# A change to a kernel

A Trainium2 kernel in raw Bass. Each change is traced through the code before it is run; then its result is given, and at the end why.

## The inputs

From the reference program:

~~~python
kernel_name = 'mk_conv_preact_d4_conv_nhwc64_99d737'
~~~

The reference program's inputs, by name, type and shape:

~~~text
x: float32 [4, 128, 64, 64]
L0_conv_W_in: float32 [256, 64]
L0_conv_conv_w: float32 [128, 4]
L0_conv_conv_b: float32 [128]
L0_conv_W_x: float32 [36, 128]
L0_conv_W_dt: float32 [128, 4]
L0_conv_b_dt: float32 [128]
L0_conv_A_log: float32 [128, 16]
L0_conv_Dp: float32 [128]
L0_conv_W_out: float32 [64, 128]
L1_conv_W_in: float32 [256, 64]
L1_conv_conv_w: float32 [128, 4]
L1_conv_conv_b: float32 [128]
L1_conv_W_x: float32 [36, 128]
L1_conv_W_dt: float32 [128, 4]
L1_conv_b_dt: float32 [128]
L1_conv_A_log: float32 [128, 16]
L1_conv_Dp: float32 [128]
L1_conv_W_out: float32 [64, 128]
L2_conv_conv_w: float32 [16, 128]
L2_conv_W1: float32 [3456, 3456]
L2_conv_b1: float32 [3456]
L2_conv_W2: float32 [3456, 3328]
L2_conv_b2: float32 [3328]
L2_conv_out_w: float32 [128, 13]
~~~

## The kernel

This version passes the check below. Parts that the changes do not touch are left out, as marked.

~~~python
import concourse.bass as bass
from concourse import mybir
from contextlib import ExitStack
fp32 = mybir.dt.float32
fp32r = mybir.dt.float32r
fp16 = mybir.dt.float16
bf16 = mybir.dt.bfloat16
ALU = mybir.AluOpType
ACT = mybir.ActivationFunctionType
AX = mybir.AxisListType
EXP_LN_TABLES = "natural_log_exp_and_others"
P = 128
B, T, N, F = 4, 128, 64, 64
PIX = N * F
G = F // 2
D = 128
S = 16
# ... lines 18 to 20 left out
def wait(eng, sem, value):
    if isinstance(value, int) and value <= 0:
        return
    eng.wait_ge(sem, value)
# ... lines 25 to 53 left out
    def __init__(self, nc, sem, tag, X, C, scale_g, bias_g, stats, temps, mean_ps, var_ps, first=0):
# ... lines 55 to 279 left out
def prepare(nc, sem, ins, X, C, Ms, norm, s_x):
    with Memory(nc, "start") as m:
# ... lines 282 to 304 left out
        with nc.Block() as block:
# ... lines 306 to 313 left out
            def _(pool):
# ... lines 315 to 320 left out
                for part in range(2):
                    if part:
                        pool.wait_ge(s_done, part + 1)
                    nc.gpsimd.affine_select(out=rows, in_=rows, compare_op=ALU.not_equal, fill=1.0,
                                            base=-BLOCK * part, pattern=[[-1, S], [0, P]],
# ... lines 326 to 351 left out
            def _(dve):
# ... lines 353 to 363 left out
                def copy_turned(i):
# ... lines 365 to 369 left out
                    for part in range(4):
                        c_from = x_at + R + part // 2 * S
                        nc.vector.tensor_copy(M["w_bc"][:, part * 2 * S:part * 2 * S + S],
                                              turn_ps[i][:, c_from:c_from + S])
                        nc.vector.tensor_copy(M["w_bc"][:, part * 2 * S + S:(part + 1) * 2 * S],
# ... lines 375 to 421 left out
PER_IMAGE = N // CHUNK_N
# ... lines 423 to 443 left out
STAT_UNITS = (2, 6, 7, 10, 13, 14, 15, 16)
def stat_at(c, s):
# ... lines 446 to 449 left out
    j, slot = divmod((c - PER_IMAGE - 1) * len(STAT_UNITS) + STAT_UNITS.index(s), 2 * G)
    return (j + B, slot) if j < B else None
def mamba_layers(nc, sem, tag, X, C, Ms, norm, s_x):
    c_dram = nc.dram_tensor(f"{tag}_c_rows", (2, BLOCK, TOK), fp32, kind="Internal").ap()
    with Memory(nc, tag) as m:
# ... lines 455 to 665 left out
        def act_unit(act, c, par, s):
            unit = c * S + s
            if s == 0:
                wait(act, s_dt, c + 1)
                if is_first(c):
# ... lines 671 to 740 left out
        def is_first(c):
            return c == 0
# ... lines 743 to 760 left out
        def behind(c, par, s, lag):
            if s >= lag:
                return c, par, s - lag
            return None if is_first(c) else (c - 1, 1 - par, S + s - lag)
# ... lines 765 to 770 left out
        def pe_unit(pe, c, par, s, prep):
# ... lines 772 to 777 left out
            if s == OUT_AT and not is_first(c):
# ... lines 779 to 781 left out
        def act_both(act, c, par, s, prep):
# ... lines 783 to 786 left out
            if s == ADD_AT and not is_first(c):
                act_add(act, c - 1)
        def dve_unit(dve, c, par, s, prep):
            dve_drive(dve, c, par, s)
            if s == GATE_AT and not is_first(c):
# ... lines 792 to 808 left out
        with nc.Block() as block:
# ... lines 810 to 844 left out
            def _(pool):
                nc.gpsimd.memset(zero[:, :], 0.0).then_inc(s_edge, 1)
                for slot in range(DECAYS):
                    nc.gpsimd.memset(decay[:, slot, :].rearrange("p (q t) -> p q t", t=T)[:, :, 0:1],
# ... lines 849 to 869 left out
def top_blocks(nc, sem, tag, X, C, W, scale_g, bias_g):
    rec_dram = nc.dram_tensor(f"{tag}_rec", (3, 2, ROWS, WCOLS), bf16, kind="Internal").ap()
    with Memory(nc, tag) as m:
# ... lines 873 to 876 left out
        def slot(i):
# ... lines 878 to 882 left out
        def load_tile(sp, i):
# ... lines 884 to 887 left out
            sp.dma_start(slot(i)[:, 0:hi - lo], W[w][k * P:(k + 1) * P, lo:hi],
                         max_dma_last_dim=8192).then_inc(s_ring[i % (2 * WSLOTS)], 16)
        with Memory(nc, tag + "a") as a:
# ... lines 891 to 948 left out
            with nc.Block() as block:
# ... lines 950 to 1092 left out
                def _(pe):
                    ident = C["ident"]
                    def turn(i):
                        wait(pe, s_flat, i + 1)
                        wait(pe, s_xtc, i - 1)
                        for part in range(4):
                            last = nc.tensor.transpose(xt_ps[i % 2][:, part * P:(part + 1) * P],
                                                       flat[:, i % FLAT, part * P:(part + 1) * P], ident[:, :])
# ... lines 1101 to 1145 left out
        with Memory(nc, tag + "b") as b_:
# ... lines 1147 to 1190 left out
            with nc.Block() as block:
                @block.sync
                def _(sp):
# ... lines 1194 to 1198 left out
                    for part, ready in ((0, s_high), (1, s_mid), (2, s_low)):
                        sp.wait_ge(ready, len(pieces(OUT)))
                        for c, width in ((0, WCOLS), (1, OUT - WCOLS)):
                            sp.dma_start(rec_dram[part, c, :, 0:width],
                                         rec[part][c * ROWS:(c + 1) * ROWS, 0:width]).then_inc(s_kept[part], 16)
                    load_grid(sp, 0)
                @block.tensor
                def _(pe):
                    def product(first, lhs, width):
# ... lines 1208 to 1215 left out
                        for k in range(KT):
# ... lines 1217 to 1219 left out
                            for i, c, at, n in spans:
                                last = nc.tensor.matmul(acc[i][lanes[c], 0:n], lhs(k),
                                                        slot(first + 2 * k + c)[:, i * BANK:i * BANK + n],
# ... lines 1223 to 1352 left out
def small_attentions(nc, sem, tag, C, scales, kept):
    DEPTH = 4
# ... lines 1355 to 1367 left out
    with Memory(nc, tag) as m:
# ... lines 1369 to 1393 left out
        s_el = sem(f"{tag}_exp_low")
        s_et = [sem(f"{tag}_exp_turned{i}") for i in range(DEPTH)]
# ... lines 1396 to 1408 left out
        def wait_slot(eng, r):
            if r >= DEPTH:
                wait(eng, s_et[r % DEPTH], 16 * (r // DEPTH))
# ... lines 1412 to 1437 left out
        def pe_values(pe, r):
# ... lines 1439 to 1443 left out
            wait(pe, s_et[r % DEPTH], 16 * (r // DEPTH + 1))
# ... lines 1445 to 1470 left out
        def pool_low(pool, r):
# ... lines 1472 to 1475 left out
            nc.gpsimd.tensor_tensor(ehl[:, at, n:2 * n], s_sb[:, at, 0:n], ehl[:, at, 0:n], ALU.subtract).then_inc(s_el, 1)
        def dve_scores(dve, r):
            j = tiles[r][0]
            wait(dve, s_el, r - DEPTH + 1)
# ... lines 1480 to 1504 left out
            w = N // scale
            view = result[:, b, :].rearrange("p (y x) -> p y x", x=w + 2)
            rows = P // w
            wait(dve, s_ot, r + 1)
            nc.vector.tensor_copy(view[:, 1 + i * rows:1 + (i + 1) * rows, 1:w + 1],
                                  t_ps[:, 0:P].rearrange("p (y x) -> p y x", x=w)).then_inc(s_x, 1)
        def dve_edges(dve, j):
            scale, _, _, result, b = images[j]
            w = N // scale
            view = result[:, b, :].rearrange("p (y x) -> p y x", x=w + 2)
            wait(dve, s_x, tiles_before[j + 1])
            for to, at in ((0, 1), (w + 1, w)):
                nc.vector.tensor_copy(view[:, 1:w + 1, to], view[:, 1:w + 1, at]).then_inc(s_side, 1)
            dve.wait_ge(s_side, 2 * j + 2)
            for to, at in ((0, 1), (w + 1, w)):
                nc.vector.tensor_copy(view[:, to, :], view[:, at, :]).then_inc(s_edge, 1)
        with nc.Block() as block_:
            @block_.sync
            def _(sp):
                def keep(j):
                    scale, _, _, result, b = images[j]
                    wait(sp, s_edge, 2 * j + 2)
                    sp.dma_start(kept[scale][:, b, :], result[:, b, :]).then_inc(s_kept, 16)
                for r in range(T_):
                    j, i = tiles[r]
                    n, at = images[j][1], r % DEPTH
                    if i == 0:
                        wait(sp, s_xl, blocks_before[j + 1])
                        wait(sp, s_pv, tiles_before[max(j - 1, 0)])
                        sp.dma_start_transpose(vt[:, j % 2, 0:n // P, 0:P], xl[:, j % IMAGES, 0:n]).then_inc(s_vt[j % 2], 16)
                        sp.dma_start_transpose(vt[:, j % 2, 0:n // P, P:2 * P], xh[:, j % IMAGES, 0:n]).then_inc(s_vt[j % 2], 16)
                    wait(sp, s_pv, r - DEPTH + 1)
                    wait(sp, s_eh, r + 1)
                    wait(sp, s_el, r + 1)
                    sp.dma_start_transpose(etl[:, at, 0:2 * n // P, :], ehl[:, at, 0:2 * n]).then_inc(s_et[at], 16)
                for j in range(J):
                    keep(j)
                sp.wait_ge(s_kept, 16 * J)
            @block_.tensor
            def _(pe):
                for r in range(T_ + TURN):
                    if tile_at(r):
                        pe_scores(pe, r)
                    if tile_at(r - VALUES):
                        pe_values(pe, r - VALUES)
                    if tile_at(r - TURN):
                        pe_turn(pe, r - TURN)
            @block_.scalar
            def _(act):
                act.preload_act_table_set(EXP_LN_TABLES)
                for r in range(T_ + TURN):
                    if tile_at(r - 1):
                        act_exp(act, r - 1)
                    if tile_at(r - NORMALISE):
                        act_low(act, r - NORMALISE)
            @block_.vector
            def _(dve):
                nc.vector.memset(vt[:, :, :, 2 * P:2 * P + 1], 1.0).then_inc(s_one, 1)
                stage(dve, 0)
                for r in range(T_ + TURN):
                    if tile_at(r - NORMALISE):
                        dve_inverse(dve, r - NORMALISE)
                    if tile_at(r):
                        dve_scores(dve, r)
                        dve_shift(dve, r)
                    if tile_at(r - NORMALISE):
                        dve_out(dve, r - NORMALISE)
                    if tile_at(r - TURN):
                        dve_update(dve, r - TURN)
                    if tile_at(r) and tiles[r][1] == 0 and tiles[r][0] + 1 < J:
                        stage(dve, tiles[r][0] + 1)
                    if tile_at(r - TURN) and (r - TURN == T_ - 1 or tiles[r - TURN + 1][1] == 0):
                        dve_edges(dve, tiles[r - TURN][0])
            @block_.gpsimd
            def _(pool):
                for r in range(T_ + TURN):
                    if tile_at(r - 1):
                        pool_low(pool, r - 1)
def attention(nc, sem, tag, C, n, small, full, small_out):
    W = min(BANK, n)
# ... lines 1585 to 1591 stand in the diff
    EXN = n // EXPW
    SLOTS = min(4, 2 * NB)
    G4 = MT // NB
    V = 2 * P + 16
    LEAD = min(4, QT)
    with Memory(nc, tag) as m:
        if full:
            X, scale_g, bias_g, kept = full
            xn = m.sb("xn", [P, W])
            W2, W4 = N // 2 + 2, N // 4 + 2
            small2 = m.sb("small2", [P, 6, W2])
            small4 = m.sb("small4", [P, 4, W4])
        xh = m.sb("xh", [P, 2, n], fp16)
        xl = m.sb("xl", [P, 2, n], fp16)
        vt = m.sb("vt", [P, MT, V], fp16)
        s_sb = m.sb("s_sb", [P, 2, n])
        eh = m.sb("eh", [P, PARTS, KEYS], fp16)
        el = m.sb("el", [P, PARTS, KEYS], fp16)
        et = m.sb("et", [P, 2, 2 * PARTS, PMT, P], fp16)
        tile_max = m.sb("tile_max", [P, 2, NB])
        row_max = m.sb("row_max", [P, 1])
        shift = m.sb("shift", [P, 2])
        inv = m.sb("inv", [P, 2])
        low = m.sb("low", [P, 2, P])
        out = m.sb("out", [P, 2, P])
        s_ps = [m.ps(f"s_ps{i}", [P, BANK]) for i in range(SLOTS)]
        o_ps = [m.ps(f"o_ps{i}", [P, BANK]) for i in range(2)]
        t_ps = m.ps("t_ps", [P, BANK])
        if full:
            band_ps = m.ps("band_ps", [P, BANK])
            tall2 = band_ps[:, 0:8 * W2].rearrange("p (y s x) -> p y s x", s=2, x=W2)
            tall4 = band_ps[:, 8 * W2:8 * (W2 + W4)].rearrange("p (y s x) -> p y s x", s=4, x=W4)
        s_one = sem(f"{tag}_ones_set")
        s_mul = sem(f"{tag}_x_scaled")
        s_xn = sem(f"{tag}_x_normed")
        s_xh = sem(f"{tag}_x_high")
        s_xl = sem(f"{tag}_x_low")
        s_vt = [sem(f"{tag}_values_turned{i}") for i in range(PARTS)]
        s_s = sem(f"{tag}_scores")
        s_copy = sem(f"{tag}_scores_copied")
        s_rmax = sem(f"{tag}_row_max")
        s_neg = sem(f"{tag}_shift_ready")
# ... lines 1634 to 1640 stand in the diff
        s_out = sem(f"{tag}_normalised")
        s_ot = sem(f"{tag}_output_turned")
        s_x = sem(f"{tag}_x_updated")
        s_small = sem(f"{tag}_small_loaded")
        s_part2 = sem(f"{tag}_half_size_rows_begun")
        s_tall2 = sem(f"{tag}_half_size_rows")
        s_part4 = sem(f"{tag}_quarter_size_rows_begun")
        s_tall4 = sem(f"{tag}_quarter_size_rows")
        s_mid2 = sem(f"{tag}_half_size_middle_added")
        s_side2 = sem(f"{tag}_half_size_sides_added")
        s_mid4 = sem(f"{tag}_quarter_size_middle_added")
        s_band = sem(f"{tag}_band_added")
        BLOCKS = n // W
        def stage(dve, b, blk):
            cols = slice(blk * W, (blk + 1) * W)
            count = b * BLOCKS + blk
            if b >= 2:
                wait(dve, s_s, (b - 1) * QT * NB)
                for part in range(PARTS):
                    wait(dve, s_vt[part], 32 * (b - 1))
            if full:
                rows = W // F
                src = X[:, b * PIX + blk * W:b * PIX + (blk + 1) * W].rearrange("p (h g e) -> p h g e", h=rows, e=2)
                x = xn[:, :]
                dst = x.rearrange("p (h g e) -> p h g e", h=rows, e=2)
                per = lambda t: t[:, b * G:(b + 1) * G].unsqueeze(1).unsqueeze(3).to_broadcast([P, rows, G, 2])
                wait(dve, s_xl, count)
                nc.vector.tensor_tensor(dst, src, per(scale_g), ALU.mult).then_inc(s_mul, 1)
                dve.wait_ge(s_mul, count + 1)
                nc.vector.tensor_tensor(dst, dst, per(bias_g), ALU.add).then_inc(s_xn, 1)
                dve.wait_ge(s_xn, count + 1)
            else:
                x = small[:, b, cols]
            nc.vector.tensor_copy(xh[:, b % 2, cols], x).then_inc(s_xh, 1)
# ... lines 1675 to 1683 stand in the diff
            if kb == 0:
                wait(pe, s_xl, (b + 1) * BLOCKS)
            wait(pe, s_copy, step + 1 - SLOTS)
            mine = bass.ds(i * P, P)
            keys = slice(kb * W, (kb + 1) * W)
            bank = s_ps[(par * NB + kb) % SLOTS][:, 0:W]
            nc.tensor.matmul(bank, xh[:, b % 2, mine], xh[:, b % 2, keys], start=True, stop=False)
            nc.tensor.matmul(bank, xh[:, b % 2, mine], xl[:, b % 2, keys], start=False, stop=False)
            nc.tensor.matmul(bank, xl[:, b % 2, mine], xh[:, b % 2, keys], start=False, stop=True).then_inc(s_s, 1)
        def pe_values(pe, b, i, par, kb):
            r = b * QT + i
            for mt in range(kb * G4, (kb + 1) * G4):
                part, j = mt // PMT, mt % PMT
                slot = par * PARTS + part
                if mt == 0:
                    wait(pe, s_out, r - 1)
# ... lines 1700 to 1706 stand in the diff
                                                start=False, stop=False)
                if mt == MT - 1:
                    lows()
                    last = high(True)
                else:
                    high(False)
                    last = lows()
                if j == PMT - 1:
                    last.then_inc(s_pv, 1)
        def pe_turn(pe, b, i, par):
            r = b * QT + i
            wait(pe, s_out, r + 1)
            wait(pe, s_x, r)
            nc.tensor.transpose(t_ps[:, 0:P], out[:, par, :], C["ident"][:, :]).then_inc(s_ot, 1)
        def act_exp(act, b, i, par, j):
            r = b * QT + i
            part, off = j * EXPW // KEYS, j * EXPW % KEYS
# ... lines 1724 to 1730 stand in the diff
        def act_low(act, b, i, par):
            r = b * QT + i
            wait(act, s_inv, r + 1)
            wait(act, s_out, r - 1)
            nc.scalar.activation(low[:, par, :], o_ps[par][:, 0:P], ACT.Copy, scale=inv[:, par:par + 1]).then_inc(s_low, 1)
        def pool_low(pool, b, i, par, j):
            r = b * QT + i
            part, off = j * EXPW // KEYS, j * EXPW % KEYS
# ... lines 1739 to 1745 stand in the diff
            r = b * QT + i
            wait(dve, s_s, r * NB + kb + 1)
            if not is_first(b, i, 1):
                wait(dve, s_el, (r - 2) * EXN + kb * W // EXPW + 1)
            nc.vector.tensor_scalar(s_sb[:, par, kb * W:(kb + 1) * W], s_ps[(par * NB + kb) % SLOTS][:, 0:W], 0.0, None,
                                    ALU.add, ALU.max, accum_out=tile_max[:, par, kb:kb + 1]).then_inc(s_copy, 1)
        def dve_shift(dve, b, i, par):
            r = b * QT + i
            wait(dve, s_copy, (r + 1) * NB)
            wait(dve, s_neg, r)
            nc.vector.tensor_reduce(row_max[:, :], tile_max[:, par, :], axis=AX.X, op=ALU.max).then_inc(s_rmax, 1)
            wait(dve, s_rmax, r + 1)
            if not is_first(b, i, 1):
                wait(dve, s_e, (r - 1) * EXN)
            nc.vector.tensor_scalar(shift[:, par:par + 1], row_max[:, :], -1.0, SHIFT_UP, ALU.mult,
                                    ALU.add).then_inc(s_neg, 1)
        def dve_inverse(dve, b, i, par):
            r = b * QT + i
            wait(dve, s_pv, (r + 1) * PARTS)
            nc.vector.reciprocal(inv[:, par:par + 1], o_ps[par][:, 2 * P:2 * P + 1]).then_inc(s_inv, 1)
        def dve_out(dve, b, i, par):
            r = b * QT + i
            wait(dve, s_low, r + 1)
            wait(dve, s_ot, r - 1)
            nc.vector.scalar_tensor_tensor(out[:, par, :], o_ps[par][:, P:2 * P], inv[:, par:par + 1], low[:, par, :],
                                           ALU.mult, ALU.add).then_inc(s_out, 1)
        def dve_update(dve, b, i, par):
            r = b * QT + i
            wait(dve, s_ot, r + 1)
            if full:
                at = X[:, bass.ds(i * P + b * PIX, P)]
                nc.vector.tensor_tensor(at, at, t_ps[:, 0:P], ALU.add).then_inc(s_x, 1)
            else:
                w = {PIX // 4: N // 2, PIX // 16: N // 4}[n]
                rows = P // w
                to = small_out[:, b, bass.ds((i * rows + 1) * (w + 2) + 1, rows * (w + 2))]
                nc.vector.tensor_copy(to.rearrange("p (y x) -> p y x", x=w + 2)[:, :, 0:w],
                                      t_ps[:, 0:P].rearrange("p (y x) -> p y x", x=w)).then_inc(s_x, 1)
        def dve_band(dve, b, k, piece):
            g = b * (QT // 4) + k
            rows = X[:, bass.ds(k * 4 * P + b * PIX, 4 * P)]
            x2 = rows.rearrange("p (y x s) -> p y x s", x=N // 2, s=2)
            x4 = rows.rearrange("p (y x s) -> p y x s", x=N // 4, s=4)
            rows2, rows4 = (t.rearrange("p y s x -> p (y s) x") for t in (tall2, tall4))
            w2, w4 = N // 2, N // 4
            if piece == 0:
                wait(dve, s_small, 32 * g + 32)
                wait(dve, s_side2, 2 * g)
                wait(dve, s_band, 4 * g)
                for s in range(2):
                    nc.vector.tensor_scalar(tall2[:, :, s, :], small2[:, 2 * s:2 * s + 4, :], 0.25, None,
                                            ALU.mult).then_inc(s_part2, 1)
            if piece == 1:
                wait(dve, s_band, 4 * g)
                for s, share in enumerate((0.375, 0.125, 0.125, 0.375)):
                    at = s // 2 * 2
                    nc.vector.tensor_scalar(tall4[:, :, s, :], small4[:, at:at + 2, :], share, None,
                                            ALU.mult).then_inc(s_part4, 1)
            if piece == 2:
                wait(dve, s_part2, 2 * g + 2)
                for s in range(2):
                    nc.vector.scalar_tensor_tensor(tall2[:, :, s, :], small2[:, 1:5, :], 0.75, tall2[:, :, s, :],
                                                   ALU.mult, ALU.add).then_inc(s_tall2, 1)
            if piece == 3:
                wait(dve, s_part4, 4 * g + 4)
                for s, share in enumerate((0.625, 0.875, 0.875, 0.625)):
                    nc.vector.scalar_tensor_tensor(tall4[:, :, s, :], small4[:, 1:3, :], share, tall4[:, :, s, :],
                                                   ALU.mult, ALU.add).then_inc(s_tall4, 1)
            if piece == 4:
                wait(dve, s_tall2, 2 * g + 2)
                for s in range(2):
                    nc.vector.scalar_tensor_tensor(x2[:, :, :, s], rows2[:, :, 1:w2 + 1], 0.75, x2[:, :, :, s],
                                                   ALU.mult, ALU.add).then_inc(s_mid2, 1)
            if piece == 5:
                wait(dve, s_mid2, 2 * g + 2)
                for s in range(2):
                    nc.vector.scalar_tensor_tensor(x2[:, :, :, s], rows2[:, :, 2 * s:2 * s + w2], 0.25, x2[:, :, :, s],
                                                   ALU.mult, ALU.add).then_inc(s_side2, 1)
            if piece == 6:
                wait(dve, s_side2, 2 * g + 2)
# ... lines 1826 to 1836 left out
        def is_first(b, i, upto):
            return isinstance(i, int) and b * QT + i <= upto
# ... lines 1839 to 1843 left out
        INVERSE_AT, OUT_AT, TURN_AT, UPDATE_AT = 0, min(1, NB - 1), min(2, NB - 1), min(4, NB - 1)
        def pe_slot(pe, b, i, par):
            now, values, done = (behind(b, i, par, k) for k in (0, 2, 3))
            for kb in range(NB):
                if now:
                    pe_scores(pe, *now, kb)
                if values:
                    pe_values(pe, *values, kb)
                if done and kb == TURN_AT:
                    pe_turn(pe, *done)
        def act_slot(act, b, i, par):
            exps, done = (behind(b, i, par, k) for k in (1, 3))
            for j in range(EXN):
                if exps:
                    act_exp(act, *exps, j)
                if done and j == 0:
                    act_low(act, *done)
        def pool_slot(pool, b, i, par):
            exps = behind(b, i, par, 1)
            for j in range(EXN):
                if exps:
                    pool_low(pool, *exps, j)
        def dve_slot(dve, b, i, par, j=0, k=0):
            now, done = (behind(b, i, par, k) for k in (0, 3))
            for kb in range(NB):
                if done and kb == INVERSE_AT:
                    dve_inverse(dve, *done)
                if now:
                    dve_scores(dve, *now, kb)
                if now and kb == NB - 1:
                    dve_shift(dve, *now)
                if done and kb == OUT_AT:
                    dve_out(dve, *done)
                if full and b < B and (j, kb) in PIECE_AT:
                    dve_band(dve, b, k, PIECE_AT[j, kb])
                if done and kb == UPDATE_AT:
                    if full and j == 3:
                        wait(dve, s_band, 4 * (b * (QT // 4) + k + 1))
                    dve_update(dve, *done)
            if isinstance(i, int) and b + 1 < B:
                for blk in range(BLOCKS):
                    if blk * LEAD // BLOCKS == i:
                        stage(dve, b + 1, blk)
        def dve_slots(dve):
            for b in range(B):
                for i in range(LEAD):
                    dve_slot(dve, b, i, i % 2, i, 0)
                if QT > LEAD:
                    with dve.Fori(1, QT // 4) as k:
                        for j in range(4):
                            dve_slot(dve, b, 4 * k + j, j % 2, j, k)
            for i in range(3):
                dve_slot(dve, B, i, i % 2, i, 0)
        def slots(eng, slot):
            for b in range(B):
                for i in range(LEAD):
                    slot(eng, b, i, i % 2)
                if QT > LEAD:
                    with eng.Fori(LEAD // 2, QT // 2) as k:
                        slot(eng, b, 2 * k, 0)
                        slot(eng, b, 2 * k + 1, 1)
            for i in range(3):
                slot(eng, B, i, i % 2)
        with nc.Block() as block_:
            @block_.sync
            def _(sp):
                def load_small(g):
                    wait(sp, s_tall2, 2 * g)
                    wait(sp, s_tall4, 4 * g)
                    b, k = divmod(g, QT // 4)
                    for tile, scale, rows in ((small2, 2, 4), (small4, 4, 2)):
                        w = N // scale + 2
                        sp.dma_start(tile[:, :, :], kept[scale][:, b, k * rows * w:(k + 1) * rows * w + 2 * w].rearrange(
                            "p (y x) -> p y x", x=w)).then_inc(s_small, 16)
                if full:
                    load_small(0)
                for b in range(B):
                    for i in range(QT):
                        if full and i % 4 == 1 and b * QT + i + 4 <= B * QT:
                            load_small((b * QT + i) // 4 + 1)
                        r, par = b * QT + i, i % 2
                        for part in range(PARTS):
                            slot = par * PARTS + part
# ... lines 1927 to 1935 stand in the diff
                                tiles = slice(part * PMT, (part + 1) * PMT)
                                keys = slice(part * KEYS, (part + 1) * KEYS)
                                sp.dma_start_transpose(vt[:, tiles, 0:P], xl[:, b % 2, keys]).then_inc(s_vt[part], 16)
                                sp.dma_start_transpose(vt[:, tiles, P:2 * P], xh[:, b % 2, keys]).then_inc(s_vt[part], 16)
            @block_.tensor
            def _(pe):
                slots(pe, pe_slot)
            @block_.scalar
            def _(act):
                act.preload_act_table_set(EXP_LN_TABLES)
                slots(act, act_slot)
            @block_.vector
            def _(dve):
                nc.vector.memset(vt[:, :, 2 * P:2 * P + 1], 1.0).then_inc(s_one, 1)
                for blk in range(BLOCKS):
                    stage(dve, 0, blk)
                dve_slots(dve)
            @block_.gpsimd
            def _(pool):
                slots(pool, pool_slot)
def store_x(nc, sem, X, out):
    s = sem("x_stored")
    with nc.Block() as block:
        @block.sync
        def _(sp):
            for b in range(B):
                sp.dma_start(out[b].rearrange("t n f -> t (n f)"), X[:, b * PIX:(b + 1) * PIX]).then_inc(s, 16)
            sp.wait_ge(s, B * 16)
def program(nc, ins, out):
    stack = ExitStack()
    with stack:
        def sem(name):
            return stack.enter_context(nc.semaphore(name))
        def sb(name, shape, dt=fp32):
            return stack.enter_context(nc.sbuf_tensor(name, shape, dt))
        X = sb("X", [P, B * PIX])
        C = {"ident": sb("ident", [P, P]), "one": sb("one", [P, P])}
        scale_g = sb("scale_g", [P, B * G])
        bias_g = sb("bias_g", [P, B * G])
        with Memory(nc, "mamba") as m:
            C["minus"] = m.sb("minus", [P, P], fp32r)
            C["pick"] = m.sb("pick", [P, len(DVE_UNITS) * P], fp32r)
            Ms = [{"w_u": m.sb(f"w_u{i}", [P, TAPS * D]), "w_z": m.sb(f"w_z{i}", [P, D]), "w_dt": m.sb(f"w_dt{i}", [P, D]),
                   "w_bc": m.sb(f"w_bc{i}", [P, 4 * BLOCK]), "w_out": m.sb(f"w_out{i}", [P, F]),
                   "diag_Dp": m.sb(f"diag_Dp{i}", [P, D]), "A": m.sb(f"A{i}", [P, S]),
                   "conv_b": m.sb(f"conv_b{i}", [P, 1]),
                   "b_dt": m.sb(f"b_dt{i}", [P, 1])} for i in range(2)]
            norm_c = m.sb("norm_c", [P, 2 * B, 2])
            with Semaphores(nc) as sem_m:
                s_x = [sem_m(f"x_loaded_{b}") for b in range(B)]
                norm = ImageNorm(nc, sem_m, m, X, C, scale_g, bias_g, norm_c)
                prepare(nc, sem_m, ins, X, C, Ms, norm, s_x)
                mamba_layers(nc, sem_m, "mamba", X, C, Ms, norm, s_x)
        top_blocks(nc, sem, "l2", X, C, {k: ins[f"L2_conv_{k}"] for k in
                   ("conv_w", "W1", "b1", "W2", "b2", "out_w")}, scale_g, bias_g)
        attend(nc, sem, "l3", X, C, scale_g, bias_g)
        store_x(nc, sem, X, out)
def kernel(**inputs):
    import numpy as np
    import concourse.bacc as bacc
    from concourse.bass_utils import run_bass_kernel_spmd
    nc = bacc.Bacc("TRN2", target_bir_lowering=False, num_devices=1)
    arrays, ins = {}, {}
    for name, a in inputs.items():
        a = np.ascontiguousarray(a)
        arrays[f"in_{name}"] = a
        ins[name] = nc.dram_tensor(f"in_{name}", a.shape, mybir.dt.from_np(a.dtype), kind="ExternalInput").ap()
    out = nc.dram_tensor("out", (B, T, N, F), fp32, kind="ExternalOutput").ap()
    program(nc, ins, out)
    return run_bass_kernel_spmd(nc, [arrays], core_ids=[0]).results[0]["out"]
~~~

## The check

Each version is built for the chip and then run in the instruction-level simulator with its race detector on. The run must end, and the outputs must be finite and agree with the reference within bounds. A version can fail by a data race, a semaphore race, a deadlock, NaN or inf, wrong values, a read of memory that it has not written, or a refusal by the build. The simulator fills memory that was never written with NaN and refuses most reads of bytes that still belong to an earlier tile. The race detector takes semaphore waits and drains, with what follows from them, as order. Queue order serves between TensorE's matmuls and transposes, except in the row-tile case below; on another engine it does not order a compute instruction's write after an earlier compute instruction's read, whatever the distance. It also counts as data races, when nothing orders them, two engines on one PSUM bank and 32-partition quadrant, reads included; two matmuls from different row tiles of one tiling mode into one bank and quadrant; and two Pool instructions in which different Q7 cores both read or both write the same 16 partitions, the cores being counted from each operand's start partition. A wait on an engine's compute instruction covers its earlier compute instructions. Most reads of SBUF or PSUM bytes last written under another tensor's name are refused, padding included.

## Change 1, to the kernel above

~~~diff
--- before.py
+++ after.py
@@ -1585,7 +1585,7 @@
     NB = n // W
     MT = n // P
     QT = n // P
-    PARTS = min(2, NB)
+    PARTS = min(4, NB)
     KEYS = n // PARTS
     PMT = KEYS // P
     EXPW = min(2 * BANK, KEYS)
@@ -1634,7 +1634,8 @@
         s_eh = sem(f"{tag}_exp_high")
         s_e = sem(f"{tag}_exp_ready")
         s_el = sem(f"{tag}_exp_low")
-        s_et = [sem(f"{tag}_exp_turned{i}") for i in range(2 * PARTS)]
+        s_eht = [sem(f"{tag}_exp_high_turned{i}") for i in range(2 * PARTS)]
+        s_elt = [sem(f"{tag}_exp_low_turned{i}") for i in range(2 * PARTS)]
         s_pv = sem(f"{tag}_values_added")
         s_inv = sem(f"{tag}_denominator_inverse")
         s_low = sem(f"{tag}_low_values_scaled")
@@ -1675,9 +1676,9 @@
             dve.wait_ge(s_xh, count + 1)
             nc.vector.tensor_tensor(xl[:, b % 2, cols], x, xh[:, b % 2, cols], ALU.subtract).then_inc(s_xl, 1)
         def turned(r, par):
-            return 16 * (r - par) + 32
+            return 8 * (r - par) + 16
         def turned_before(r, par):
-            return 16 * (r + par)
+            return 8 * (r + par)
         def pe_scores(pe, b, i, par, kb):
             r = b * QT + i
             step = r * NB + kb
@@ -1700,7 +1701,8 @@
                     wait(pe, s_one, 1)
                 if j == 0:
                     wait(pe, s_vt[part], 32 * (b + 1))
-                    wait(pe, s_et[slot], turned(r, par))
+                    wait(pe, s_eht[slot], turned(r, par))
+                    wait(pe, s_elt[slot], turned(r, par))
                 high = lambda stop: nc.tensor.matmul(o_ps[par][:, 0:2 * P + 1], et[:, 0, slot, j, :], vt[:, mt, 0:2 * P + 1],
                                                      start=(mt == 0), stop=stop)
                 lows = lambda: nc.tensor.matmul(o_ps[par][:, P:2 * P + 1], et[:, 1, slot, j, :], vt[:, mt, P:2 * P + 1],
@@ -1724,7 +1726,7 @@
             if j == 0:
                 wait(act, s_neg, r + 1)
             if off == 0 and not is_first(b, i, 0):
-                wait(act, s_et[(1 - par) * PARTS + part], turned_before(r, par))
+                wait(act, s_eht[(1 - par) * PARTS + part], turned_before(r, par))
             src = s_sb[:, par, j * EXPW:(j + 1) * EXPW]
             nc.scalar.activation(eh[:, part, off:off + EXPW], src, ACT.Exp, bias=shift[:, par:par + 1]).then_inc(s_eh, 1)
             nc.scalar.activation(src, src, ACT.Exp, bias=shift[:, par:par + 1]).then_inc(s_e, 1)
@@ -1739,7 +1741,7 @@
             wait(pool, s_eh, r * EXN + j + 1)
             wait(pool, s_e, r * EXN + j + 1)
             if off == 0 and not is_first(b, i, 0):
-                wait(pool, s_et[(1 - par) * PARTS + part], turned_before(r, par))
+                wait(pool, s_elt[(1 - par) * PARTS + part], turned_before(r, par))
             nc.gpsimd.tensor_tensor(el[:, part, off:off + EXPW], s_sb[:, par, j * EXPW:(j + 1) * EXPW],
                                     eh[:, part, off:off + EXPW], ALU.subtract).then_inc(s_el, 1)
         def dve_scores(dve, b, i, par, kb):
@@ -1927,9 +1929,9 @@
                             ready = r * EXN + (part + 1) * EXN // PARTS
                             wait(sp, s_pv, (r - 2) * PARTS + part + 1)
                             wait(sp, s_eh, ready)
-                            sp.dma_start_transpose(et[:, 0, slot, :, :], eh[:, part, :]).then_inc(s_et[slot], 16)
+                            sp.dma_start_transpose(et[:, 0, slot, :, :], eh[:, part, :]).then_inc(s_eht[slot], 16)
                             wait(sp, s_el, ready)
-                            sp.dma_start_transpose(et[:, 1, slot, :, :], el[:, part, :]).then_inc(s_et[slot], 16)
+                            sp.dma_start_transpose(et[:, 1, slot, :, :], el[:, part, :]).then_inc(s_elt[slot], 16)
                             if i == 0:
                                 wait(sp, s_xl, (b + 1) * BLOCKS)
                                 wait(sp, s_pv, (r - 1) * PARTS + part + 1)
~~~

### Trace

1. Hunks in diff order.
 - `PARTS = min(4, NB)`: changes KEYS, PMT, EXPW, EXN and the part axis of `eh`, `el`, `et`, `s_vt`.
 - `s_et` becomes `s_eht` and `s_elt`, each with 2 * PARTS semaphores.
 - `turned` and `turned_before` are halved.
 - `pe_values` waits on both lists.
 - `act_exp` waits only on `s_eht` before it writes `eh`.
 - `pool_low` waits only on `s_elt` before it writes `el`.
 - On SP the transpose of `eh` increments `s_eht[slot]` and that of `el` increments `s_elt[slot]`.

2. Shapes. The call site in `attend` and the value of BANK are left out. With n = 4096 and BANK = 512: W = 512, NB = 8, MT = QT = 32, PARTS = 4, KEYS = 1024, PMT = 8, EXPW = 1024, EXN = 4. `eh` and `el` stay 4096 fp16 per partition. `et` is 2 * 8 * 8 * 128 elements, against 2 * 4 * 16 * 128 before, the same size. With EXN = 4 and PARTS = 4, act step j has part = j and off = 0 every time, so from row 1 on the turned wait runs on every step.

3. Semaphore supply. `s_vt` grows by 2, and 16 semaphores stand where 4 stood, so 14 more in all. The other `sem` calls are partly left out, so the total cannot be formed. The printed lines show no overrun.

4. Are the new counts right? Slot par * 4 + part is filled once per row of parity par, with +16 on each list. Row 0: 8 * 0 + 16 = 16. Row 1, par 1: 8 * 0 + 16 = 16. Row 2: 32. Row 31, par 1: 8 * 30 + 16 = 256, and it is the sixteenth odd row, 16 * 16 = 256. `turned_before` for r = 1, par 1: 8 * 2 = 16, the count after row 0. For r = 2, par 0: 16, the count after row 1. For r = 17, par 1: 144, and row 16 is the ninth even row, 9 * 16. All agree.

5. Can two increments of one list be in flight together? The next row on a slot, r + 2, passes `wait(sp, s_pv, (r - 2) * PARTS + part + 1)`, with r there being the new row, so PE has finished part `part` of row r. PE had waited for the full `s_eht` and `s_elt` counts first. No overlap, so a full count is unambiguous, as the Trainium skill's DMA page demands when it says only the full 16 means that the data landed.

6. `s_pv` and `ready`. j == PMT - 1 falls at mt = 7, 15, 23, 31, four increments a row, which matches `(r + 1) * PARTS` in `dve_inverse`. `ready = r * 4 + (part + 1)`: row 0 part 0 gives 1, row 0 part 3 gives 4, row 1 part 0 gives 5. The exp and low steps are counted 4 per row, so these fit.

7. Values. `s_vt[part]` gets 32 per image and part, PE waits for `32 * (b + 1)`, and `stage` loops over all PARTS. The slices `part * PMT` cover tiles 0-7, 8-15, 16-23, 24-31. Both transposes remain on SP, one stream, so no second transposing stream appears.

8. Who uses `el`? Pool writes `el[:, part, :]` for row r after `s_elt` of row r - 1, which the transpose of `el` raises once it has completed. That is the only printed reader of `el`, so Pool's wait is enough.

9. Who uses `eh`? There are two readers per row: the SP transpose into `et[:, 0, slot]`, and Pool's `tensor_tensor(el..., s_sb..., eh[:, part, ...], ALU.subtract)`. Formerly Act waited for both transposes on `s_et`. The low transpose is issued after `wait(sp, s_el, ready)`, so that wait also covered Pool's read of `eh`. Now Act waits only for the high transpose. Is Pool's read of row r - 1 still ordered before Act's write of row r?

10. First trip: r = 1, part 0. Act waits `s_neg >= 2` and `s_eht[0] >= 16`, then writes `eh[:, 0, 0:1024]`. The high transpose of row 0 part 0 is issued after `s_eh >= 1`; its `s_pv` value is (0 - 2) * 4 + 1, negative, so no wait is emitted. `s_el >= 1` comes on SP only after that DMA is issued. So `s_eht[0] = 16` says nothing about Pool's subtraction of row 0, step 0.

11. Can `s_neg >= 2` carry it? `dve_shift` of row 1 needs `s_copy >= 16`. `dve_scores` of row 1 skips its `s_el` wait, since `is_first(b, i, 1)` holds. The `s_e` wait there is skipped as well. PE's scores depend on `s_xl` and `s_copy`, and no row of values has begun in slots 0 and 1. No path passes through Pool.

12. Middle trip: r = 10, part 2. `s_eht` of row 9 part 2 follows SP's wait on `s_el` for row 9 part 1, one part short. DVE's scores of row 10 at kb = 7 wait for `s_el >= 8 * 4 + 3 + 1 = 36`, which is rows 0 to 8 only. PE in slot 10 holds values of row 8. `act_low` in that region serves rows 7 and 8, whose `s_inv` goes back to `s_pv` of those rows. Pool's step for row 9 part 2, the 39th (9 * 4 + 3), is covered by none of them.

13. Does the Act stream supply it? Act's own waits are `s_neg`, `s_eht`, `s_inv` and `s_out`; none names `s_el` or `s_elt`. Pool itself waits on `s_eh` and `s_e`, which orders Act before Pool and not the reverse. The write after read on `eh` is open on nearly every row and part.

14. Other places. `s_sb` is still held by `s_el` in `dve_scores`, since row r uses the buffer of row r - 2. SP cannot block Act in a circle: the high transpose waits on `s_eh` of the same row and `s_pv` of row r - 2, both earlier work. `et` reuse is held by `s_pv`.

15. Weighing. The counts, slots and shapes agree, and no cycle of waits appears. The one fault is Act's write of `eh[:, part, :]` against Pool's read of the same bytes from the row before, from r = 1 on. In practice Pool may often finish early, but the detector judges order by waits, and no wait gives it. The forecast is a data race between ScalarE and Pool on `eh`.

Verdict before the run: it fails with a data race (chance of passing: 4 in 100).

### Result

The version failed with a data race.

~~~text
RaceCondition: Single-core race (core 0)
WRITE(l3s1_eh) without proper synchronization with prior op READ(l3s1_eh) which is Pool instruction #1621, but this WRITE is only synchronized with Pool instructions through #1620.
Prior Instruction I-41557 :  PL TensorTensor wait:S[l3s1_exp_ready]>=1 out=[dt.float16@l3s1_el_set:[[4096, 128], [1, 1024]]] in=[dt.float32@l3s1_s_sb_set:[[8192, 128], [1, 1024]], dt.float16@l3s1_eh_set:[[4096, 128], [1, 1024]]] op=AluOpType.subtract  update:S[l3s1_exp_low]++1
Current Instruction I-38462 : ACT Activation wait:S[l3s1_exp_high_turned0]>=16 out=[dt.float16@l3s1_eh_set:[[4096, 128], [1, 1024]]] in=[dt.float32@l3s1_s_sb_set+4096:[[8192, 128], [1, 1024]], dt.float32@l3s1_shift_set+1:[[2, 128], [1, 1]], 1, 0] func=ActivationFunctionType.Exp  update:S[l3s1_exp_high]++1
~~~

## Trying a fix

Steps 9 and 10 found it: the ACT write waiting for `exp_high_turned0` >= 16 is row 1, part 0; the unordered read, Pool #1621 with `exp_ready` >= 1, is row 0, step 0. ACT reaches only #1620. `act_exp` must wait on `s_el` for the previous row's same part.

~~~diff
--- before.py
+++ after.py
@@ -1728,4 +1728,5 @@
             if off == 0 and not is_first(b, i, 0):
                 wait(act, s_eht[(1 - par) * PARTS + part], turned_before(r, par))
+                wait(act, s_el, (r - 1) * EXN + (part + 1) * EXN // PARTS)
             src = s_sb[:, par, j * EXPW:(j + 1) * EXPW]
             nc.scalar.activation(eh[:, part, off:off + EXPW], src, ACT.Exp, bias=shift[:, par:par + 1]).then_inc(s_eh, 1)
~~~

For row 1, part 0 the new count is 1, Pool's subtraction of row 0; for row 10, part 2 it is 39, the step that step 12 missed. No circle forms: Pool's row r - 1 needs Act's row r - 1 and the low transpose of row r - 2, both earlier. The semaphore stays in Pool's order, and the split lists remain. A second hidden race is the remaining risk, a small one. Chance of passing: 89 in 100.

The patched version passed the check.

The run confirms that the added `s_el` wait closes the fault under the check, and that the check finds no second one; the patched version was not run on a chip. It cures the fault, and keeps the split lists. It gives up only the unsafe overlap of Act's write and Pool's read on the same part of `eh`. Two wordings are wrong: "must wait on `s_el`", since `s_elt` would serve too, and "step 12 missed", since step 12 named that step as uncovered.

## Why change 1 failed

The rule comes from the check: only semaphore waits and drains, with what follows from them, order Act's write after Pool's read. Before the change the combined `s_et` counted both transposes, 32 for each fill, and SP issues that of `el` only after `wait(sp, s_el, ready)`. Act's one wait thus covered Pool's subtraction.

A chip would be exposed too. The Trainium skill's overview says that engines run in parallel, synchronise only through semaphores, and that unsynchronised access to the same memory is a real hazard. Pool could subtract the new row's `eh` from the old row's exponentials; how often is not known.

The trace in hindsight. Steps 9 and 10 decided it, and both hold: they named the lost cover and the exact pair. Step 1 is false in one point: with the values of step 2, EXPW was min(1024, 2048) = 1024 and EXN was 4 before the change as well, so neither changes; nothing later rests on it. Recounted: 8 * 30 + 16 = 256, 8 * 18 = 144, 8 * 4 + 3 + 1 = 36, 9 * 4 + 3 = 39, and 12 + 2 = 14 more semaphores. The shapes of step 2 rested on the left-out BANK and call site; the message's 4096 and 1024 for `eh` agree with them. The lags used in steps 11 and 12 rest on the attention's own `behind`, which is left out. The patched version settles that the semaphore supply of step 3 suffices and that the new counts hold under the check.

To carry over. When a semaphore counting several completions is split among its waiters, list every earlier access that each waiter's next access must follow, and check that each one ordered only through the removed increment is still ordered by a wait or a drain, or by what follows from them.
